# A change to a kernel

A Trainium2 kernel in Tile for eight cores. Each change is traced through the code before it is run; then its result is given, and at the end why.

## The inputs

From the reference program:

~~~python
kernel_name = 'mk_sandwich_d2_jaxref_r8_3f8e07'
~~~

The reference program's inputs, by name, type and shape, before any split over the cores:

~~~text
L0_attn_x: bfloat16 [1, 2048, 128]
L0_attn_w_qkv: bfloat16 [384, 128]
L0_attn_w_proj: bfloat16 [128, 128]
L0_attn_b_proj: bfloat16 [128]
L0_ffn_gate_w: bfloat16 [8, 128]
L0_ffn_expert_w: bfloat16 [8, 128, 128]
L1_attn_Wq: bfloat16 [128, 128]
L1_attn_bq: bfloat16 [128]
L1_attn_Wk: bfloat16 [128, 128]
L1_attn_bk: bfloat16 [128]
L1_attn_Wv: bfloat16 [128, 128]
L1_attn_bv: bfloat16 [128]
L1_attn_Wo: bfloat16 [128, 128]
L1_attn_bo: bfloat16 [128]
L1_ffn_w_router: bfloat16 [128, 8]
L1_ffn_w_gating: bfloat16 [128, 8]
L1_ffn_w_gate: bfloat16 [8, 128, 512]
L1_ffn_w_up: bfloat16 [8, 128, 512]
L1_ffn_w_down: bfloat16 [8, 512, 128]
~~~

## The kernel

This version passes the check below. Parts that the changes do not touch are left out, as marked.

~~~python
import heapq
import numpy as np
import concourse.bass as bass
import concourse.tile as tile
from concourse import mybir
F32 = mybir.dt.float32
BF16 = mybir.dt.bfloat16
U32 = mybir.dt.uint32
I32 = mybir.dt.int32
ALU = mybir.AluOpType
ACTF = mybir.ActivationFunctionType
AX = mybir.AxisListType
GROUP = [list(range(8))]
EPS = 1e-5
SCALE = 8.0 ** -0.5
L_LO, L_HI = 1e-20, 1e30
CHUNKS = [(0, 128), (128, 64), (192, 64)]
BIG = 1e30
def input_shard_spec():
    return {}
def kernel(tc: tile.TileContext, ins: dict, outs: list) -> None:
    nc = tc.nc
    out = outs[0]
    full = {k: v[tuple(slice(None) for _ in v.shape)] for k, v in ins.items()}
    K(nc, tc, full, out).run()
class Threads:
    def __init__(self):
        self.heap, self.n, self.now = [], 0, 0.0
    def spawn(self, gen, at=None):
        self.n += 1
        heapq.heappush(self.heap, (self.now if at is None else at, self.n, gen))
    def run(self):
        while self.heap:
            self.now, n, gen = heapq.heappop(self.heap)
            dt = next(gen, None)
            if dt is not None:
                heapq.heappush(self.heap, (self.now + dt, n, gen))
def drain(g):
    for _ in g:
        pass
class K:
    def __init__(self, nc, tc, ins, out):
        self.nc, self.tc, self.ins, self.out = nc, tc, ins, out
        self.open = 0
    def run(self):
        tc = self.tc
        with (
            tc.sbuf_pool(name="const", bufs=1) as self.cp,
            tc.sbuf_pool(name="work", bufs=2) as self.wp,
            tc.sbuf_pool(name="ptile", bufs=4) as self.pp,
            tc.sbuf_pool(name="hidden", bufs=4) as self.hp,
            tc.psum_pool(name="ps_s", bufs=2) as self.ps_s,
            tc.psum_pool(name="ps_o", bufs=2) as self.ps_o,
            tc.psum_pool(name="ps_m", bufs=2) as self.ps_m,
        ):
            self.body()
    def m_tile(self, shape, dt=F32):
        return self.ps_m.tile(shape, dt, name="misc")
    def slot(self, shape, dt=F32):
        while self.open >= 2:
            yield 0.1
        self.open += 1
        return self.m_tile(shape, dt)
    def rel(self):
        self.open -= 1
    def transpose_to(self, dst, src, eng=None):
        nc = self.nc
        n = src.shape[1]
        p = src.shape[0]
        t = self.m_tile([n, p], BF16)
        nc.tensor.transpose(t[:], src, self.ident[:p, :p])
        (eng or nc.vector).tensor_copy(dst, t[:])
    def rsqrt(self, v, name, eps=EPS):
        nc = self.nc
        p, n = v.shape[0], v.shape[1]
        r = self.wp.tile([128, n], F32, name=name)
        if eps is not None:
            ve = self.wp.tile([128, n], F32, name=name + "e")
            nc.gpsimd.tensor_scalar(ve[:p], v, eps, None, op0=ALU.add)
            v = ve[:p]
        nc.gpsimd.tensor_tensor(r[:p], v, self.mhalf[:p, 0:n], op=ALU.pow)
        return r
    def stats(self, src, tag):
        nc = self.nc
        p = src.shape[0]
        st = self.wp.tile([128, 6], F32, name="st" + tag)
        mv = self.wp.tile([128, 2], F32, name="mv" + tag)
        nc.vector.bn_stats(st[:p], src)
        nc.vector.bn_aggr(mv[:p], st[:p])
        return mv
    def col(self, name):
        return self.wp.tile([128, 1], F32, name=name)
    def cov2(self, a, b, tag):
        p = a.shape[0]
        junk = self.wp.tile([128, 128], F32, name="junk")
        c = self.col("cov" + tag)
        self.nc.vector.scalar_tensor_tensor(junk[:p], a, 2.0 / 128, b, op0=ALU.mult, op1=ALU.mult, accum_out=c[:p])
        return c
    def var_sum(self, va, ra, c2, vb, tag):
        nc = self.nc
        p = va.shape[0]
        t, v = self.col("vs" + tag), self.col("vt" + tag)
        nc.vector.tensor_scalar(t[:p], va, ra, c2, op0=ALU.mult, op1=ALU.add)
        nc.vector.tensor_scalar(v[:p], t[:p], ra, vb, op0=ALU.mult, op1=ALU.add)
        return v
    def body(self):
        nc, tc, ins, cp, wp = self.nc, self.tc, self.ins, self.cp, self.wp
        x = ins["L0_attn_x"]
        nc.scalar.preload_act_table_set("exp_and_others")
        xall = cp.tile([128, 16, 128], BF16, name="xall")
        xsrc = x[0].rearrange("(p t) c -> p t c", t=16)
        wqkv0 = cp.tile([128, 3, 128], BF16, name="wqkv0")
# ... lines 113 to 116 left out
        xo = cp.tile([128, 2, 128], BF16, name="xo")
# ... lines 118 to 127 left out
        dm32 = cp.tile([128, 16], F32, name="dm32")
# ... lines 129 to 133 left out
        self.rm32 = cp.tile([128, 8], F32, name="rm32")
        nc.scalar.dma_start(out=self.rm32[:], in_=rtab[bass.ds(pid, 1), :, :])
        ones = cp.tile([128, 512], BF16, name="ones")
# ... lines 137 to 139 left out
        self.ident = cp.tile([128, 128], BF16, name="ident")
        nc.gpsimd.affine_select(out=self.ident[:], in_=ones[:, 0:128], pattern=[[-1, 128]], compare_op=ALU.is_equal,
                                fill=0.0, base=0, channel_multiplier=1)
        self.mhalf = cp.tile([128, 4], F32, name="mhalf")
        nc.vector.memset(self.mhalf[:], -0.5)
        hm8 = cp.tile([128, 16], BF16, name="hm8")
        nc.gpsimd.affine_select(out=hm8[:], in_=ones[:, 0:16], pattern=[[-8, 16]], compare_op=ALU.is_ge,
                                fill=0.0, base=0, channel_multiplier=1)
        nc.gpsimd.affine_select(out=hm8[:], in_=hm8[:], pattern=[[8, 16]], compare_op=ALU.is_ge,
                                fill=0.0, base=7, channel_multiplier=-1)
        nc.gpsimd.tensor_tensor(hm8[:, 0:8], hm8[:, 0:8], hm8[:, 8:16], op=ALU.add)
        hm = cp.tile([128, 8, 128], BF16, name="hmask")
        nc.scalar.copy(hm[:], hm8[:, 0:8].unsqueeze(2).broadcast_to([128, 8, 128]))
        self.hmask = hm
        def transposed(src, name, act=False):
            n = src.shape[0]
            t = yield from self.slot([128, n], BF16)
            nc.tensor.transpose(t[:], src, self.ident[:n, :n])
            yield 0.45
            d = cp.tile([128, n], BF16, name=name)
            (nc.scalar.copy if act else nc.vector.tensor_copy)(d[:], t[:])
            self.rel()
            self.wt[name] = d
            yield 0.15
        def layer(tag, **kw):
            return dict(tag=tag, kT=cp.tile([128, 2048], BF16, name=f"kT{tag}"),
                        v=cp.tile([128, 16, 16, 9], BF16, name=f"v{tag}"),
                        qm=[cp.tile([128, 8, n], BF16, name=f"qm{tag}{c}") for c, (_, n) in enumerate(CHUNKS)], **kw)
        L0 = self.L0 = layer("0", wqT="wqT0", wkT="wkT0", wvT="wvT0", kb=None, qb=None)
        L1 = self.L1 = layer("1", wqT="wqT1", wkT="wkT1", wvT="wvT1", kb=None, qb=None)
        self.wt = {}
        self.ready = set()
        nc.scalar.copy(L0["v"][:, :, :, 8:9], ones[:, 0:256].rearrange("p (a b c) -> p a b c", a=16, c=1))
        xoT = cp.tile([128, 2, 128], BF16, name="xoT")
        def own(h, cs):
            xn = wp.tile([128, 128], BF16, name="xn")
            mv = self.stats(xo[:, h, :], "q")
            r = self.rsqrt(mv[:, 1:2], "rsq")
            yield 1.4
            nc.vector.tensor_scalar(xn[:], xo[:, h, :], mv[:, 0:1], r[:], op0=ALU.subtract, op1=ALU.mult)
            yield 0.35
            t = yield from self.slot([128, 128], BF16)
            nc.tensor.transpose(t[:], xn[:], self.ident[:])
            yield 0.25
            nc.vector.tensor_copy(xoT[:, h, :], t[:])
            self.rel()
            yield 0.25
            for c in cs:
                t0, n = CHUNKS[c]
                yield from self.make_q(L0, xoT[:, h, t0 - 128 * h:t0 - 128 * h + n], c, pool=(h == 1))
        def group(t0, n, early):
            mv = wp.tile([128, 4, 2], F32, name="mvx")
            st = wp.tile([128, 4, 6], F32, name="stx")
            for i in range(n):
                nc.vector.bn_stats(st[:, i], xall[:, t0 + i, :])
            for i in range(n):
                nc.vector.bn_aggr(mv[:, i, :], st[:, i])
            r = self.rsqrt(mv[:, 0:n, 1], "rsx")
            yield 0.42 * n + 1.0
            xh = wp.tile([128, 4, 128], BF16, name="xh")
# ... lines 200 to 207 left out
            xT = wp.tile([128, 4, 128], BF16, name="xT")
# ... lines 209 to 213 left out
        def load_w(name, shape, src, eng=None):
            t = cp.tile(shape, BF16, name=name)
            (eng or nc.sync).dma_start(out=t[:], in_=src)
            return t
        xoc = [xo[:, 0, :]]
        for c in (1, 2):
            t = cp.tile([64, 128], BF16, name=f"xo{c}")
            nc.sync.dma_start(out=t[:], in_=xo[64 * c - 64:64 * c, 1, :])
            xoc.append(t[:])
        self.xo = xoc
        wp0 = load_w("wp0", [128, 128], ins["L0_attn_w_proj"])
        bp0 = load_w("bp0", [1, 128], ins["L0_attn_b_proj"].unsqueeze(0))
        gw = load_w("gw", [8, 128], ins["L0_ffn_gate_w"])
        w1 = {k: load_w("w1" + k, [128, 128], ins["L1_attn_W" + k]) for k in "qkvo"}
        ew = load_w("ew", [128, 8, 128], ins["L0_ffn_expert_w"].rearrange("e f h -> f e h"))
        bo = load_w("bo", [1, 128], ins["L1_attn_bo"].unsqueeze(0))
        bcol = {}
        for k in "qk":
            t = cp.tile([128, 1], BF16, name="bcol" + k)
            nc.sync.dma_start(out=t[:], in_=ins["L1_attn_b" + k].unsqueeze(1))
            bcol[k] = t
        bv = load_w("bv", [128, 1], ins["L1_attn_bv"].unsqueeze(1))
        wrg = cp.tile([128, 2, 8], BF16, name="wrg")
        nc.sync.dma_start(out=wrg[:, 0, :], in_=ins["L1_ffn_w_router"])
        nc.sync.dma_start(out=wrg[:, 1, :], in_=ins["L1_ffn_w_gating"])
        wg = load_w("wg", [128, 8, 512], ins["L1_ffn_w_gate"].rearrange("e h f -> h e f"))
        wu = load_w("wu", [128, 8, 512], ins["L1_ffn_w_up"].rearrange("e h f -> h e f"))
        wd = load_w("wd", [128, 8, 4, 128], ins["L1_ffn_w_down"].rearrange("e (t p) h -> p e t h", p=128))
        self.w = dict(bp0=bp0, wrg=wrg, wg=wg, wu=wu, wd=wd)
        def proj(src, name):
            perm = self.perm[name]
            yield from transposed(src, name)
            r = {1: [self.wt[name]], 2: []}
            for a in range(2):
                d = cp.tile([64, 128], BF16, name=f"{name}h{a}")
                t = yield from self.slot([64, 128], BF16)
                nc.tensor.transpose(t[:], perm[:, a].rearrange("o p d -> o (p d)"), self.ident[:])
                yield 0.4
                nc.vector.tensor_copy(d[:], t[:])
                self.rel()
                yield 0.2
                r[2].append(d)
            self.wt[name] = r
        self.perm = {}
        def fills():
            self.rl = cp.tile([128, 6, 16], F32, name="rl")
            nc.gpsimd.memset(self.rl[:], 1.0)
            self.neg = cp.tile([128, 2], F32, name="neg")
            nc.gpsimd.memset(self.neg[:, 0:1], -1.0)
            nc.gpsimd.memset(self.neg[:, 1:2], -10.0)
            self.ident32 = cp.tile([128, 128], F32, name="ident32")
            nc.gpsimd.tensor_copy(self.ident32[:], self.ident[:])
            yield 1.0
            iota8 = cp.tile([128, 8], F32, name="iota8")
            nc.gpsimd.iota(iota8[:], pattern=[[1, 8]], base=0, channel_multiplier=0,
                           allow_small_or_imprecise_dtypes=True)
            self.iota8 = iota8
            self.pz = {}
            for n in (128, 64):
                for j in range(n // 16):
                    t = cp.tile([128, 16, n], BF16, name=f"pz{n}_{j}")
# ... lines 275 to 280 left out
            self.dmask = cp.tile([128, 16], BF16, name="dmask")
            nc.gpsimd.tensor_copy(self.dmask[:], dm32[:])
            for k in "qk":
                t32 = cp.tile([128, 1], F32, name="bcol32" + k)
                nc.gpsimd.tensor_copy(t32[:], bcol[k][:])
                L1[k + "b"] = t32
            for k, src in (("wpT", wp0), ("woT", w1["o"])):
                perm = cp.tile([128, 2, 8, 8], BF16, name="perm" + k)
                nc.gpsimd.tensor_copy(perm[:], src[:].rearrange("o (p a d) -> o a p d", a=2, d=8))
                self.perm[k] = perm
        def prep():
# ... lines 292 to 294 left out
            ewT = cp.tile([128, 8, 128], BF16, name="ewT")
# ... lines 296 to 308 left out
            bps = yield from self.slot([1, 128])
            nc.tensor.matmul(bps[:], lhsT=bv[:], rhs=self.wt["woT"][1][0][:], start=True, stop=True)
            yield 0.4
            bo1 = cp.tile([1, 128], BF16, name="bo1")
# ... lines 313 to 316 left out
        def center(c):
            n = CHUNKS[c][1]
            st = wp.tile([128, 6], F32, name="sto")
            mv = cp.tile([128, 2], F32, name=f"mvo{c}")
            nc.vector.bn_stats(st[:n], xoc[c])
            nc.vector.bn_aggr(mv[:n], st[:n])
            yield 0.6
            xc = cp.tile([128, 128], F32, name=f"xoc{c}")
            nc.vector.tensor_scalar(xc[:n], xoc[c], mv[:n, 0:1], None, op0=ALU.subtract)
            ve = cp.tile([128, 1], F32, name=f"vxe{c}")
            nc.vector.tensor_scalar(ve[:n], mv[:n, 1:2], EPS, None, op0=ALU.add)
            self.xoc[c], self.vxe[c], self.mx[c] = xc, ve, mv[:n, 0:1]
            yield 0.4
        def chain(*gens):
            for g in gens:
                yield from g
        self.every = [cp.tile([128, 8, n], BF16, name=f"every{c}") for c, (_, n) in enumerate(CHUNKS)]
        self.x2 = [None] * 3
        E = mybir.EngineType
        with tc.manual_schedule(engines={E.PE, E.Activation, E.DVE, E.Pool}):
            th = self.threads = Threads()
            th.spawn(chain(transposed(wqkv0[:, 1, :], "wkT0", True), transposed(wqkv0[:, 0, :], "wqT0", True),
                           transposed(wqkv0[:, 2, :], "wvT0", act=True)), 2.9)
            th.spawn(own(0, [0]), 3.7)
            for (t0, n), at in zip(groups, (2.4, 5.0, 8.5, 14.0, 20.0)):
                th.spawn(group(t0, n, t0 == 0), at)
            th.spawn(chain(own(1, [1, 2]), center(0), center(1), center(2)), 24.0)
            th.spawn(fills(), 6.0)
            th.spawn(prep(), 25.0)
            th.spawn(self.stream(), 5.0)
            th.run()
            rv = self.flag_value()
        with tc.If(rv > 0, preferred_fallthrough_block=False):
            self.safe()
    def safe(self):
        L0, L1 = self.L0, self.L1
        self.causal_bias()
        for c in range(3):
            keys = [(k, None) for k in range(16)]
            drain(self.att(L0, c, keys, shift=self.true_max(L0, c, keys)))
            drain(self.mid(c))
        for c in range(3):
            drain(self.att(L1, c, self.keys1(c), shift=self.true_max(L1, c, self.keys1(c))))
            drain(self.tail(c))
    def keys1(self, c):
        t0, n = CHUNKS[c]
        return [(k, None) for k in range(t0 // 16)] + [(t0 // 16 + j, j) for j in range(n // 16)]
    def causal_bias(self):
        nc, cp = self.nc, self.cp
        st = cp.tile([128, 8, 8, 16], BF16, name="cb")
        eq = cp.tile([128, 8, 8, 16], BF16, name="cbe")
        nc.gpsimd.memset(st[:], 0.0)
        nc.gpsimd.affine_select(out=st[:], in_=st[:], pattern=[[-16, 8], [0, 8], [-1, 16]], compare_op=ALU.is_ge,
                                fill=-BIG, base=0, channel_multiplier=1)
        nc.gpsimd.memset(eq[:], 1.0)
        nc.gpsimd.affine_select(out=eq[:], in_=eq[:], pattern=[[-16, 8], [0, 8], [-1, 16]], compare_op=ALU.is_equal,
                                fill=0.0, base=0, channel_multiplier=1)
        for j in range(8):
            nc.vector.tensor_tensor(eq[:, j], eq[:, j], self.rm32[:].unsqueeze(2).broadcast_to([128, 8, 16]),
                                    op=ALU.mult)
            nc.vector.tensor_tensor(st[:, j], st[:, j], eq[:, j], op=ALU.add)
        self.cb = st
    def true_max(self, L, c, keys):
        nc, wp = self.nc, self.wp
        n = CHUNKS[c][1]
        nm = wp.tile([128, 16], F32, name="tm")
        nc.vector.memset(nm[:n], -BIG)
        for i in range(0, len(keys), 4):
            part = keys[i:i + 4]
            k0 = part[0][0]
            for h in range(16):
# ... lines 388 to 392 left out
                if part[0][1] is not None:
                    j0 = part[0][1]
                    sb = self.cp.tile([128, 4, 128], F32, name="tmb")
# ... lines 396 to 398 left out
                m1 = wp.tile([128, 1], F32, name="tm1")
                nc.vector.tensor_reduce(m1[:n], src, axis=AX.XY, op=ALU.max)
                nc.vector.tensor_tensor(nm[:n, h:h + 1], nm[:n, h:h + 1], m1[:n], op=ALU.max)
        nb = wp.tile([128, 16], BF16, name="tmn")
        nc.vector.tensor_scalar(nb[:n], nm[:n], -1.0, None, op0=ALU.mult)
        t = self.m_tile([16, n], BF16)
        nc.tensor.transpose(t[:], nb[:n], self.ident[:n, :n])
        mT = wp.tile([16, n], BF16, name=f"tmT{n}")
        nc.vector.tensor_copy(mT[:], t[:])
        row = self.cp.tile([1, 16, n], BF16, name=f"tmrow{n}")
        for h in range(16):
            nc.sync.dma_start(out=row[:, h, :], in_=mT[h:h + 1, :])
        return row[:]
    def make_q(self, L, xT, c, pool=False):
        nc = self.nc
        n = CHUNKS[c][1]
        q = yield from self.slot([128, n])
        nc.tensor.matmul(q[:], lhsT=self.wt[L["wqT"]][:], rhs=xT, start=True, stop=True)
        yield 0.4
        qs = self.wp.tile([128, n], BF16, name=f"qs{n}")
        if L["qb"] is None:
            nc.vector.tensor_copy(qs[:], q[:])
        else:
            nc.vector.tensor_scalar(qs[:], q[:], L["qb"][:], None, op0=ALU.add)
        self.rel()
        if pool:
            yield 0.4
        (nc.gpsimd if pool else nc.vector).tensor_tensor(
            L["qm"][c][:], self.hmask[:, :, 0:n], qs[:].unsqueeze(1).broadcast_to([128, 8, n]), op=ALU.mult)
        self.ready.add(("q", L["tag"], c))
    def make_kv(self, L, kmov, vst, k0, early=False):
        nc = self.nc
        n = len(vst)
        k = yield from self.slot([128, 128 * n])
        nc.tensor.matmul(k[:], lhsT=self.wt[L["wkT"]][:], rhs=kmov, start=True, stop=True)
        yield 0.25 + 0.1 * n
        dst = L["kT"][:, 128 * k0:128 * (k0 + n)]
        if L["kb"] is None:
            (nc.scalar.copy if early else nc.vector.tensor_copy)(dst, k[:])
        else:
            nc.vector.tensor_scalar(dst, k[:], L["kb"][:], None, op0=ALU.add)
        self.rel()
        yield 0.1
        v = yield from self.slot([128, n, 128])
        for i in range(n):
            nc.tensor.matmul(v[:, i, :], lhsT=vst[i], rhs=self.wt[L["wvT"]][:], start=True, stop=True)
        for b in range(n):
            self.ready.add(("k", L["tag"], k0 + b))
        yield 0.26 * n + 0.2
        self.rel()
        (nc.scalar.copy if early else nc.vector.tensor_copy)(L["v"][:, k0:k0 + n, :, 0:8], v[:].rearrange("p a (h d) -> p a h d", d=8))
    def kv_from(self, L, c):
        nc = self.nc
        t0, n = CHUNKS[c]
        J = n // 16
        eb = self.cp.tile([128, J, 8, 16], BF16, name=f"eb{n}")
        nc.vector.tensor_copy(eb[:].rearrange("p j r c -> p r j c"),
                              self.every[c][:].rearrange("p r (j c) -> p r j c", c=16))
        yield 0.5
        for g in range(J // 4):
            kmov = eb[:, 4 * g:4 * g + 4].rearrange("p j r c -> p (j r c)")
            vst = [eb[:, 4 * g + i].rearrange("p r c -> p (r c)") for i in range(4)]
            yield from self.make_kv(L, kmov, vst, t0 // 16 + 4 * g)
            yield 0.5
    def stream(self):
        L0, L1 = self.L0, self.L1
        full0 = [(k, None) for k in range(16)]
        pend = []
        for L, c in ((L0, 0), (L0, 1), (L1, 0), (L0, 2), (L1, 1), (L1, 2)):
            yield from self.att(L, c, full0 if L is L0 else self.keys1(c), pend)
        while pend:
            pend.pop(0)()
            yield 0.3
    def att(self, L, c, keys, pend=None, shift=None):
# ... lines 473 to 476 left out
        nu = 2 // q
        hb = 8 // nu
        units = [(kb, j, u) for kb, j in keys for u in range(nu)]
        alone = pend is None
        if alone:
            pend = []
        box = []
        def pv(m, pt, kb, u):
            def go():
                if not box:
                    box.extend(self.ps_o.tile([128, 16 // q, 9 * q], F32, name="o") for _ in range(2))
                last = m == len(units) - 1
                for b in range(2):
                    for i in range(0, hb, q):
                        h = 8 * b + hb * u + i
                        for r in range(2):
                            p = slice(64 * r, 64 * r + 64)
                            nc.tensor.matmul(box[r][:, h // q],
                                             lhsT=pt[p, b, i:i + q, :].rearrange("p h q -> p (h q)"),
                                             rhs=L["v"][p, kb, h:h + q, :].rearrange("p h d -> p (h d)"),
                                             start=(m == 0 and b == 0 and i == 0),
                                             stop=(last and b == 1 and i + q == hb), skip_group_check=True)
                if last:
                    self.o = tuple(box)
                    if not alone:
                        self.threads.spawn(self.mid(c) if L is self.L0 else self.tail(c), self.threads.now + 0.2)
            return go
        mask = None
        for m, (kb, j, u) in enumerate(units):
            while not alone and not {("q", L["tag"], c), ("k", L["tag"], kb)} <= self.ready:
                yield 0.2
            s = self.ps_s.tile([128, 2, 512], F32, name="s")
            c0 = 16 * (j or 0)
            w = n - c0
            for b in range(2):
                p = slice(64 * b, 64 * b + 64)
                nc.tensor.matmul(s[:, b, 0:hb * w], lhsT=L["kT"][p, 128 * kb:128 * kb + 128],
                                 rhs=qm[p, hb * u:hb * u + hb, c0:n], start=True, stop=shift is None)
            if shift:
                for b in range(2):
                    nc.tensor.matmul(s[:, b, 0:hb * w], lhsT=self.ones[0:1, 0:128],
                                     rhs=shift[:, 8 * b + hb * u:8 * b + hb * u + hb, c0:n], start=False, stop=True)
            if mask:
                mask()
                mask = None
            if j is None:
                pt = self.pp.tile([128, 1024], BF16, name="pt")
                nc.scalar.activation(pt[:], s[:].rearrange("p u n -> p (u n)"), ACTF.Exp, scale=SCALE)
                pt = pt[:].rearrange("p (b h q) -> p b h q", b=2, q=n)
            else:
                pt = self.pz[n, j][:].rearrange("p (b h) q -> p b h q", b=2)[:, :, hb * u:hb * u + hb, :]
                nc.scalar.activation(pt[:, :, :, c0:n], s[:, :, 0:hb * w].rearrange("p b (h w) -> p b h w", w=w),
                                     ACTF.Exp, scale=SCALE)
                def mask(pt=pt, c0=c0):
                    dg = pt[:, :, :, c0:c0 + 16]
                    nc.vector.tensor_tensor(
                        dg, dg, self.dmask[:].unsqueeze(1).unsqueeze(1).broadcast_to([128, 2, hb, 16]), op=ALU.mult)
                if m == len(units) - 1:
                    mask()
                    mask = None
            pend.append(pv(m, pt, kb, u))
            while len(pend) > (2 if j is None else 3):
                pend.pop(0)()
            yield 2 * hb * w / 1200 + 0.06
        while alone and pend:
            pend.pop(0)()
    def attn_out(self, c, wname, brow, layer, box):
        nc, wp = self.nc, self.wp
        n = CHUNKS[c][1]
        o = self.o
        tag = f"{layer}"
        q = 128 // n
        H = 16 // q
        rl = self.rl[:, 3 * layer + c, 0:H]
        os = wp.tile([128, H, 9 * q], F32, name=f"os{n}" + tag)
        nc.vector.tensor_copy(os[:], o[0][:])
        nc.vector.tensor_tensor(os[:], os[:], o[1][:], op=ALU.add)
        on = wp.tile([128, H, 8], BF16, name=f"on{n}" + tag)
        for b in range(q):
            r = slice(b * n, b * n + n)
            nc.vector.reciprocal(rl[r], os[r, :, 9 * b + 8])
        for b in range(q):
            r = slice(b * n, b * n + n)
            nc.vector.tensor_tensor(on[r], os[r, :, 9 * b:9 * b + 8], rl[r].unsqueeze(2).broadcast_to([n, H, 8]),
                                    op=ALU.mult)
        yield 1.3
        onT = wp.tile([8 * H, 128], BF16, name=f"onT{n}" + tag)
        t = yield from self.slot([8 * H, 128], BF16)
        nc.tensor.transpose(t[:], on[:].rearrange("p h d -> p (h d)"), self.ident[:])
        yield 0.35
        nc.vector.tensor_copy(onT[:], t[:])
        self.rel()
        yield 0.3
        y = yield from self.slot([n, 128])
        for b in range(q):
            nc.tensor.matmul(y[:], lhsT=onT[:, b * n:b * n + n], rhs=self.wt[wname][q][b][:], start=(b == 0), stop=False)
        nc.tensor.matmul(y[:], lhsT=self.ones[0:1, 0:n], rhs=brow[:], start=False, stop=True)
        box.append(y)
        yield 0.4
    def tp(self, dst, src):
        t = yield from self.slot([src.shape[1], src.shape[0]], BF16)
        self.nc.tensor.transpose(t[:], src, self.ident[:src.shape[0], :src.shape[0]])
        yield 0.35
        self.nc.vector.tensor_copy(dst, t[:])
        self.rel()
        yield 0.25
    def picks(self, wt, n, xT, tag, box):
        nc = self.nc
        xe = self.cp.tile([128, 8, n], BF16, name=f"xe{n}" + tag)
# ... lines 586 to 598 left out
    def mid(self, c):
        nc, wp, tc = self.nc, self.wp, self.tc
# ... lines 601 to 608 left out
        t = wp.tile([128, 128], F32, name="m_t0")
        nc.vector.tensor_scalar(t[:n], y[:], mv[:n, 0:1], r[:n], op0=ALU.subtract, op1=ALU.mult)
        self.rel()
        xb = wp.tile([128, 128], BF16, name="m_xb")
        nc.vector.tensor_tensor(xb[:n], t[:n], self.xoc[c][:n], op=ALU.add)
        yield 0.6
        xT = wp.tile([128, n], BF16, name=f"m_xT{n}")
# ... lines 616 to 619 left out
        gs = wp.tile([128, 8], F32, name="gs")
        nc.vector.tensor_copy(gs[:n], gp[:])
        self.rel()
        mx = wp.tile([128, 8], F32, name="mx")
        nc.vector.max(mx[:n], gs[:n])
        ix = wp.tile([128, 8], U32, name="ix")
        nc.vector.max_index(ix[:n], mx[:n], gs[:n])
        ixf = wp.tile([128, 1], F32, name="ixf")
        nc.vector.tensor_copy(ixf[:n], ix[:n, 0:1])
        oh = wp.tile([128, 8], BF16, name="oh")
        nc.vector.tensor_scalar(oh[:n], self.iota8[:n], ixf[:n], None, op0=ALU.is_equal)
        yield 1.0
        xc = wp.tile([128, 128], F32, name="m_xc")
# ... lines 633 to 638 left out
        z = yield from self.slot([n, 128])
        nc.tensor.matmul(z[:], lhsT=xT[:], rhs=self.ident[:], start=True, stop=False)
        for e in range(8):
            nc.tensor.matmul(z[:], lhsT=xe[:, e, :], rhs=self.wt["ewT"][:, e, :], start=False, stop=(e == 7))
        yield 1.0
        mz = self.stats(z[:], "mc")
# ... lines 645 to 649 left out
        t2 = wp.tile([128, 128], F32, name="m_t2")
        nc.vector.tensor_scalar(t2[:n], z[:], mz[:n, 0:1], rc[:n], op0=ALU.subtract, op1=ALU.mult)
        self.rel()
        x2 = self.cp.tile([128, 128], F32, name=f"x2{c}")
        nc.vector.tensor_add(x2[:n], t2[:n], xc[:n])
        v2k = self.cp.tile([128, 1], F32, name=f"v2{c}")
        nc.gpsimd.tensor_copy(v2k[:n], v2[:n])
        self.x2[c] = (x2, v2k)
        yield 1.3
        xh3 = wp.tile([128, 128], BF16, name="m_xh3")
        nc.vector.tensor_scalar(xh3[:n], x2[:n], rd[:n], None, op0=ALU.mult)
        yield 0.3
        x3T = wp.tile([128, n], BF16, name=f"x3T{n}")
        yield from self.tp(x3T[:], xh3[:n])
        self.gather(self.every[c], x3T, "R p f -> S p R f")
        yield from self.make_q(self.L1, x3T[:], c)
        yield 1.5
        yield from self.kv_from(self.L1, c)
    def gather(self, every, mine, pat):
        tc = self.tc
        with tc.collective(replica_groups=GROUP, shared_outs=[every[:]], sems=1) as cc:
            (recv,) = cc.sems
            inc = cc.remote_dma_broadcast_einops(every[:], mine[:], remote_sem=recv, repeat=pat)
            cc.wait_inc(recv, inc, acquire=[every[:]])
    def flag(self):
        nc, cp = self.nc, self.cp
        le = cp.tile([128, 96], F32, name="le")
        good = cp.tile([128, 96], F32, name="good")
        rl = self.rl[:].rearrange("p a b -> p (a b)")
        nc.vector.tensor_scalar(le[:], rl, 1.0 / L_LO, None, op0=ALU.is_le)
        nc.vector.scalar_tensor_tensor(good[:], rl, 1.0 / L_HI, le[:], op0=ALU.is_ge, op1=ALU.mult)
        f = cp.tile([128, 1], F32, name="flag1")
        nc.vector.tensor_reduce(f[:], good[:], axis=AX.X, op=ALU.min)
        self.flag8 = cp.tile([128, 8, 1], F32, name="flag8")
        self.gather(self.flag8, f, "R p f -> S p R f")
    def flag_value(self):
        nc, cp = self.nc, self.cp
        mn = cp.tile([128, 1], F32, name="flagm")
        nc.vector.tensor_reduce(mn[:], self.flag8[:].rearrange("p r f -> p (r f)"), axis=AX.X, op=ALU.min)
        bd = cp.tile([128, 1], BF16, name="flagb")
        nc.vector.tensor_scalar(bd[:], mn[:], 0.5, None, op0=ALU.is_lt)
        cnt = self.m_tile([1, 1])
        nc.tensor.matmul(cnt[:], lhsT=bd[:], rhs=self.ones[:, 0:1], start=True, stop=True)
        fl = cp.tile([1, 1], I32, name="flagi")
        nc.vector.tensor_copy(fl[:], cnt[:])
        return nc.values_load(fl[:], min_val=0, max_val=128)
    def tail(self, c):
        nc, wp, w = self.nc, self.wp, self.w
# ... lines 698 to 701 left out
        yield from self.attn_out(c, "woT", w["bo1"], 1, box)
        y = box.pop()
        mv = self.stats(y[:], "ta")
        r = self.rsqrt(mv[:n, 1:2], "rsta")
# ... lines 706 to 709 left out
        t = wp.tile([128, 128], F32, name="t_t0")
        nc.vector.tensor_scalar(t[:n], y[:], mv[:n, 0:1], r[:n], op0=ALU.subtract, op1=ALU.mult)
        self.rel()
        x3 = wp.tile([128, 128], F32, name="t_x3")
# ... lines 714 to 716 left out
        yield 1.3
        xh = wp.tile([128, 128], BF16, name="t_xh")
        nc.vector.tensor_scalar(xh[:n], x3[:n], rb[:n], None, op0=ALU.mult)
        yield 0.3
        xT = wp.tile([128, n], BF16, name=f"t_xT{n}")
        yield from self.tp(xT[:], xh[:n])
        x3m = wp.tile([128, 128], F32, name="t_x3m")
        nc.gpsimd.tensor_scalar(x3m[:n], x3[:n], self.mx[c], None, op0=ALU.add)
        rp = yield from self.slot([n, 2, 8])
        nc.tensor.matmul(rp[:].rearrange("p a e -> p (a e)"), lhsT=xT[:], rhs=w["wrg"][:], start=True, stop=True)
        if end:
            first = self.gate_up(xT, n, 0, "wg", None), self.gate_up(xT, n, 2, "wg", None)
        yield 0.3
        nm = wp.tile([128, 2], F32, name="nm")
        nc.vector.tensor_reduce(nm[:n], rp[:], axis=AX.X, op=ALU.max)
        nms = wp.tile([128, 2], F32, name="nms")
        nc.vector.tensor_tensor(nms[:n], nm[:n], self.neg[:n], op=ALU.mult)
        yield 0.4
        er = wp.tile([128, 2, 8], F32, name="er")
        ss = wp.tile([128, 2], F32, name="ss")
        for i, sc in ((0, 1.0), (1, 10.0)):
            nc.scalar.activation(er[:n, i, :], rp[:, i, :], ACTF.Exp, bias=nms[:n, i:i + 1], scale=sc,
                                 accum_out=ss[:n, i:i + 1])
        self.rel()
        yield 0.5 if end else 1.4
        cw = wp.tile([128, 8], F32, name="cw")
        cwb = wp.tile([128, 8], BF16, name="cwb")
        cs, sp, den, w3 = self.col("cs"), self.col("sp"), self.col("den"), self.col("w3")
        if end:
            nc.vector.tensor_tensor(cwb[:n], er[:n, 0, :], er[:n, 1, :], op=ALU.mult)
        nc.vector.scalar_tensor_tensor(cw[:n], er[:n, 0, :], 1.0, er[:n, 1, :], op0=ALU.mult, op1=ALU.mult,
                                       accum_out=cs[:n])
        nc.vector.tensor_scalar(sp[:n], ss[:n, 0:1], ss[:n, 1:2], 1e-9, op0=ALU.mult, op1=ALU.mult)
        nc.vector.tensor_add(den[:n], cs[:n], sp[:n])
        nc.vector.tensor_scalar(w3[:n], den[:n], den[:n], EPS if end else 4 * EPS, op0=ALU.mult, op1=ALU.mult)
        yield 0.2
        if end:
            yield from self.experts_end(xT, n, cwb, first, box)
        else:
            yield from self.experts(xT, n, cw, box)
        acc = box.pop()
        ma = self.stats(acc, "tc")
        r = self.rsqrt(ma[:n, 1:2], "rstc", w3[:n])
        yield 1.4
        t2 = wp.tile([128, 128], F32, name="t_t2")
        nc.vector.tensor_scalar(t2[:n], acc, ma[:n, 0:1], r[:n], op0=ALU.subtract, op1=ALU.mult)
        fin = wp.tile([n, 128], BF16, name=f"fin{n}")
        nc.vector.tensor_add(fin[:], t2[:n], x3m[:n])
        yield 0.3
        eo = self.cp.tile([n, 8, 128], BF16, name=f"eo{c}")
# ... lines 767 to 770 left out
    def gate_up(self, xT, n, e0, wk, gu):
        if gu is None:
            gu = self.ps_s.tile([128, 2, 512], F32, name="s")
        b = 0 if wk == "wg" else 1
        for i in range(2):
            for f in range(4):
                k = 4 * i + f
                self.nc.tensor.matmul(gu[:, b, n * k:n * k + n], lhsT=self.w[wk][:, e0 + i, 128 * f:128 * f + 128],
                                      rhs=xT[:] if b == 0 else xT[:, e0 + i, :], start=True, stop=True)
        return gu
    def experts_end(self, xT, n, cwb, first, box):
        nc, wp, w = self.nc, self.wp, self.w
        gus = list(first)
        ths = []
        def silu(p):
            th = self.hp.tile([128, 512], BF16, name="th512")
            nc.scalar.activation(th[:], gus[p][:, 0, :], ACTF.Silu)
            ths.append(th)
# ... lines 789 to 794 left out
        def down(p):
            for i in range(2):
                for f in range(4):
                    k = 4 * i + f
                    nc.tensor.matmul(yT[:], lhsT=w["wd"][:, 2 * p + i, f, :], rhs=hts[p][:, n * k:n * k + n],
                                     start=(p == 0 and k == 0), stop=(p == 3 and k == 7))
        for p in range(2):
            self.gate_up(xe, n, 2 * p, "wu", gus[p])
        for p in range(4):
            yield 0.5
            hT = self.hp.tile([128, 512], BF16, name="hT512")
            nc.vector.tensor_tensor(hT[:], ths[p][:], gus[p][:, 1, :], op=ALU.mult)
            hts.append(hT)
            if p < 2:
                gus.append(self.gate_up(xT, n, 2 * p + 4, "wg", None))
                silu(p + 2)
                self.gate_up(xe, n, 2 * p + 4, "wu", gus[p + 2])
# ... lines 812 to 815 left out
        ys = wp.tile([128, n], BF16, name="ys")
        y32 = wp.tile([128, n], F32, name="y32")
# ... lines 818 to 820 left out
        acc = yield from self.slot([n, 128])
        nc.tensor.transpose(acc[:], y32[:], self.ident32[:])
        yield 0.4
        box.append(acc[:])
    def experts(self, xT, n, cw, box):
        nc, wp, w = self.nc, self.wp, self.w
        blocks = [(e, f) for e in range(8) for f in range(4)]
        per = 256 // n
        accs = [None]
        hts = {}
        def add(e, ye):
            acc2 = wp.tile([128, 128], F32, name="t_acc")
            if accs[-1] is None:
                nc.vector.tensor_scalar(acc2[:n], ye, cw[:n, e:e + 1], None, op0=ALU.mult)
            else:
                nc.vector.scalar_tensor_tensor(acc2[:n], ye, cw[:n, e:e + 1], accs[-1][:n], op0=ALU.mult,
                                               op1=ALU.add)
            accs.append(acc2)
        todo = []
        def flush():
            for e in todo:
                ye = yield from self.slot([n, 128])
                for f in range(4):
                    nc.tensor.matmul(ye[:], lhsT=hts.pop((e, f)), rhs=w["wd"][:, e, f, :], start=(f == 0),
                                     stop=(f == 3))
                yield 0.6
                add(e, ye[:])
                self.rel()
        for b in range(0, 32, per):
            gu = yield from self.slot([128, 2, 256])
            g, u = gu[:, 0, :], gu[:, 1, :]
            for dst, wk in ((g, "wg"), (u, "wu")):
                for i, (e, f) in enumerate(blocks[b:b + per]):
                    nc.tensor.matmul(dst[:, n * i:n * i + n], lhsT=w[wk][:, e, 128 * f:128 * f + 128],
                                     rhs=xT[:], start=True, stop=True)
            yield 0.1
            th = wp.tile([128, 256], BF16, name="th256")
            hT = self.hp.tile([128, 256], BF16, name="hT256")
            nc.scalar.activation(th[:], g, ACTF.Tanh, scale=0.5)
            yield 0.9
            gg = wp.tile([128, 256], BF16, name="gg256")
            nc.vector.scalar_tensor_tensor(gg[:], th[:], 1.0, g, op0=ALU.add, op1=ALU.mult)
            nc.vector.tensor_tensor(hT[:], gg[:], u, op=ALU.mult)
            self.rel()
            for i, ef in enumerate(blocks[b:b + per]):
                hts[ef] = hT[:, n * i:n * i + n]
            yield 0.2
            yield from flush()
# ... lines 869 to 871 left out
        yield 0.2
        box.append(accs[-1][:n])
~~~

## The check

Each version is built for the chip and then run in the instruction-level simulator with its race detector on. The run must end, and the outputs must be finite and agree with the reference within bounds. A version can fail by a data race, a semaphore race, a deadlock, NaN or inf, wrong values, a read of memory that it has not written, or a refusal by the build. The simulator fills memory that was never written with NaN and refuses most reads of bytes that still belong to an earlier tile. Tile gives a tile its slot at its first write; tiles of one tag take their slots in the order in which the code first writes them, while other ready work may be reordered; a deadlock over slots is found when the kernel is built.

## Change 1, to the kernel above

~~~diff
--- before.py
+++ after.py
@@ -23,25 +23,93 @@
     out = outs[0]
     full = {k: v[tuple(slice(None) for _ in v.shape)] for k, v in ins.items()}
     K(nc, tc, full, out).run()
+def width(ap):
+    n = 1
+    for d in ap.shape[1:]:
+        n *= d
+    return n
+def estimate(eng, op, args, kw):
+    out = kw.get("out", args[0] if args else None)
+    if out is None or not hasattr(out, "shape"):
+        return 0.1
+    n = width(out)
+    if eng == "tensor":
+        if op == "transpose":
+            return 0.03 + out.shape[1] / 1200
+        if kw["lhsT"].shape[0] <= 64 and kw["rhs"].shape[0] == 64:
+            return 0.035 if n <= 18 else 0.08 + n / 2000
+        return 0.02 + n / 1500
+    if eng == "scalar":
+        return 0.055 + n / 1200
+    if eng == "vector":
+        if op in ("bn_stats", "tensor_reduce"):
+            n = width(args[1])
+        return 0.13 + n / 960
+    if eng == "gpsimd":
+        if kw.get("op") == ALU.pow:
+            return 0.35 + 0.16 * n
+        return 0.18 + n / (1000 if op == "memset" else 500)
+    return 0.0
+class Engine:
+    def __init__(self, eng, name, sched):
+        self.eng, self.name, self.sched = eng, name, sched
+    def __getattr__(self, op):
+        f = getattr(self.eng, op)
+        if not callable(f) or op.startswith("remote") or op in ("partition_id", "dma_start"):
+            return f
+        def call(*args, **kw):
+            self.sched.traced(self.name, estimate(self.name, op, args, kw))
+            return f(*args, **kw)
+        return call
+class Core:
+    def __init__(self, nc, sched):
+        self.nc = nc
+        for name in ("tensor", "vector", "scalar", "gpsimd"):
+            setattr(self, name, Engine(getattr(nc, name), name, sched))
+    def __getattr__(self, k):
+        return getattr(self.nc, k)
 class Threads:
     def __init__(self):
-        self.heap, self.n, self.now = [], 0, 0.0
+        self.heap, self.n, self.now, self.cur, self.last = [], 0, 0.0, 0.0, None
+        self.free = dict.fromkeys(("tensor", "vector", "scalar", "gpsimd"), 0.0)
+    def traced(self, eng, cost):
+        start = max(self.free[eng], self.cur + (0.15 if self.last not in (None, eng) else 0.0))
+        self.cur = self.free[eng] = start + cost
+        self.last = eng
+    def fork(self):
+        self.cur, self.last = self.now, None
     def spawn(self, gen, at=None):
         self.n += 1
         heapq.heappush(self.heap, (self.now if at is None else at, self.n, gen))
     def run(self):
         while self.heap:
             self.now, n, gen = heapq.heappop(self.heap)
+            assert self.now < 1000
+            self.fork()
             dt = next(gen, None)
-            if dt is not None:
-                heapq.heappush(self.heap, (self.now + dt, n, gen))
+            if dt is None:
+                continue
+            if isinstance(dt, At):
+                at = max(dt.t, self.now)
+            elif dt == 0:
+                at = self.now
+            elif self.last is None:
+                at = self.now + dt
+            else:
+                at = self.cur + (0.05 if self.last == "scalar" else 0.15)
+            heapq.heappush(self.heap, (at, n, gen))
+class At:
+    def __init__(self, t):
+        self.t = t
 def drain(g):
     for _ in g:
         pass
 class K:
     def __init__(self, nc, tc, ins, out):
-        self.nc, self.tc, self.ins, self.out = nc, tc, ins, out
-        self.open = 0
+        self.threads = Threads()
+        self.nc, self.tc, self.ins, self.out = Core(nc, self.threads), tc, ins, out
+        self.slots = [0.0, 0.0]
+        self.exps = [0.0]
     def run(self):
         tc = self.tc
         with (
@@ -57,12 +125,13 @@
     def m_tile(self, shape, dt=F32):
         return self.ps_m.tile(shape, dt, name="misc")
     def slot(self, shape, dt=F32):
-        while self.open >= 2:
-            yield 0.1
-        self.open += 1
+        while not self.slots or self.slots[0] > self.threads.now:
+            yield At(max(self.threads.now + 0.1, self.slots[0] if self.slots else 0.0))
+        self.slots.pop(0)
         return self.m_tile(shape, dt)
     def rel(self):
-        self.open -= 1
+        self.slots.append(self.threads.cur)
+        self.slots.sort()
     def transpose_to(self, dst, src, eng=None):
         nc = self.nc
         n = src.shape[1]
@@ -168,7 +237,7 @@
         L0 = self.L0 = layer("0", wqT="wqT0", wkT="wkT0", wvT="wvT0", kb=None, qb=None)
         L1 = self.L1 = layer("1", wqT="wqT1", wkT="wkT1", wvT="wvT1", kb=None, qb=None)
         self.wt = {}
-        self.ready = set()
+        self.ready = {}
         nc.scalar.copy(L0["v"][:, :, :, 8:9], ones[:, 0:256].rearrange("p (a b c) -> p a b c", a=16, c=1))
         xoT = cp.tile([128, 2, 128], BF16, name="xoT")
         def own(h, cs):
@@ -241,6 +310,8 @@
         wd = load_w("wd", [128, 8, 4, 128], ins["L1_ffn_w_down"].rearrange("e (t p) h -> p e t h", p=128))
         self.w = dict(bp0=bp0, wrg=wrg, wg=wg, wu=wu, wd=wd)
         def proj(src, name):
+            while name not in self.perm:
+                yield 0.3
             perm = self.perm[name]
             yield from transposed(src, name)
             r = {1: [self.wt[name]], 2: []}
@@ -334,7 +405,7 @@
         self.x2 = [None] * 3
         E = mybir.EngineType
         with tc.manual_schedule(engines={E.PE, E.Activation, E.DVE, E.Pool}):
-            th = self.threads = Threads()
+            th = self.threads
             th.spawn(chain(transposed(wqkv0[:, 1, :], "wkT0", True), transposed(wqkv0[:, 0, :], "wqT0", True),
                            transposed(wqkv0[:, 2, :], "wvT0", act=True)), 2.9)
             th.spawn(own(0, [0]), 3.7)
@@ -350,6 +421,7 @@
             self.safe()
     def safe(self):
         L0, L1 = self.L0, self.L1
+        self.threads.now, self.slots = float("inf"), [0.0, 0.0]
         self.causal_bias()
         for c in range(3):
             keys = [(k, None) for k in range(16)]
@@ -425,7 +497,7 @@
             yield 0.4
         (nc.gpsimd if pool else nc.vector).tensor_tensor(
             L["qm"][c][:], self.hmask[:, :, 0:n], qs[:].unsqueeze(1).broadcast_to([128, 8, n]), op=ALU.mult)
-        self.ready.add(("q", L["tag"], c))
+        self.ready["q", L["tag"], c] = self.threads.cur + 0.1
     def make_kv(self, L, kmov, vst, k0, early=False):
         nc = self.nc
         n = len(vst)
@@ -438,12 +510,13 @@
         else:
             nc.vector.tensor_scalar(dst, k[:], L["kb"][:], None, op0=ALU.add)
         self.rel()
-        yield 0.1
+        tk = self.threads.cur + 0.1
+        yield 0
         v = yield from self.slot([128, n, 128])
         for i in range(n):
             nc.tensor.matmul(v[:, i, :], lhsT=vst[i], rhs=self.wt[L["wvT"]][:], start=True, stop=True)
         for b in range(n):
-            self.ready.add(("k", L["tag"], k0 + b))
+            self.ready["k", L["tag"], k0 + b] = tk
         yield 0.26 * n + 0.2
         self.rel()
         (nc.scalar.copy if early else nc.vector.tensor_copy)(L["v"][:, k0:k0 + n, :, 0:8], v[:].rearrange("p a (h d) -> p a h d", d=8))
@@ -499,12 +572,16 @@
                 if last:
                     self.o = tuple(box)
                     if not alone:
-                        self.threads.spawn(self.mid(c) if L is self.L0 else self.tail(c), self.threads.now + 0.2)
+                        self.threads.spawn(self.mid(c) if L is self.L0 else self.tail(c),
+                                       self.threads.cur + 0.2)
             return go
-        mask = None
+        mask, th = None, self.threads
         for m, (kb, j, u) in enumerate(units):
-            while not alone and not {("q", L["tag"], c), ("k", L["tag"], kb)} <= self.ready:
-                yield 0.2
+            while not alone:
+                at = [self.ready.get(k) for k in (("q", L["tag"], c), ("k", L["tag"], kb))]
+                if None not in at and max(at) <= th.now:
+                    break
+                yield At(th.now + 0.1 if None in at else max(at))
             s = self.ps_s.tile([128, 2, 512], F32, name="s")
             c0 = 16 * (j or 0)
             w = n - c0
@@ -517,8 +594,11 @@
                     nc.tensor.matmul(s[:, b, 0:hb * w], lhsT=self.ones[0:1, 0:128],
                                      rhs=shift[:, 8 * b + hb * u:8 * b + hb * u + hb, c0:n], start=False, stop=True)
             if mask:
+                cur = th.cur, th.last
+                th.fork()
                 mask()
                 mask = None
+                th.cur, th.last = cur
             if j is None:
                 pt = self.pp.tile([128, 1024], BF16, name="pt")
                 nc.scalar.activation(pt[:], s[:].rearrange("p u n -> p (u n)"), ACTF.Exp, scale=SCALE)
@@ -534,10 +614,12 @@
                 if m == len(units) - 1:
                     mask()
                     mask = None
+            self.exps.append(th.cur)
+            th.fork()
             pend.append(pv(m, pt, kb, u))
             while len(pend) > (2 if j is None else 3):
                 pend.pop(0)()
-            yield 2 * hb * w / 1200 + 0.06
+            yield At(self.exps[-2])
         while alone and pend:
             pend.pop(0)()
     def attn_out(self, c, wname, brow, layer, box):
@@ -662,8 +744,9 @@
         x3T = wp.tile([128, n], BF16, name=f"x3T{n}")
         yield from self.tp(x3T[:], xh3[:n])
         self.gather(self.every[c], x3T, "R p f -> S p R f")
+        at = self.threads.now + 1.7
         yield from self.make_q(self.L1, x3T[:], c)
-        yield 1.5
+        yield At(at)
         yield from self.kv_from(self.L1, c)
     def gather(self, every, mine, pat):
         tc = self.tc
@@ -720,7 +803,7 @@
         yield 0.3
         xT = wp.tile([128, n], BF16, name=f"t_xT{n}")
         yield from self.tp(xT[:], xh[:n])
-        x3m = wp.tile([128, 128], F32, name="t_x3m")
+        x3m = self.cp.tile([128, 128], F32, name=f"t_x3m{c}")
         nc.gpsimd.tensor_scalar(x3m[:n], x3[:n], self.mx[c], None, op0=ALU.add)
         rp = yield from self.slot([n, 2, 8])
         nc.tensor.matmul(rp[:].rearrange("p a e -> p (a e)"), lhsT=xT[:], rhs=w["wrg"][:], start=True, stop=True)
@@ -739,9 +822,9 @@
                                  accum_out=ss[:n, i:i + 1])
         self.rel()
         yield 0.5 if end else 1.4
-        cw = wp.tile([128, 8], F32, name="cw")
+        cw = wp.tile([128, 8], F32, name=f"cw{c}")
         cwb = wp.tile([128, 8], BF16, name="cwb")
-        cs, sp, den, w3 = self.col("cs"), self.col("sp"), self.col("den"), self.col("w3")
+        cs, sp, den, w3 = self.col("cs"), self.col("sp"), self.col("den"), self.col(f"w3{c}")
         if end:
             nc.vector.tensor_tensor(cwb[:n], er[:n, 0, :], er[:n, 1, :], op=ALU.mult)
         nc.vector.scalar_tensor_tensor(cw[:n], er[:n, 0, :], 1.0, er[:n, 1, :], op0=ALU.mult, op1=ALU.mult,
@@ -829,7 +912,7 @@
         accs = [None]
         hts = {}
         def add(e, ye):
-            acc2 = wp.tile([128, 128], F32, name="t_acc")
+            acc2 = wp.tile([128, 128], F32, name=f"t_acc{n}")
             if accs[-1] is None:
                 nc.vector.tensor_scalar(acc2[:n], ye, cw[:n, e:e + 1], None, op0=ALU.mult)
             else:
@@ -854,8 +937,8 @@
                     nc.tensor.matmul(dst[:, n * i:n * i + n], lhsT=w[wk][:, e, 128 * f:128 * f + 128],
                                      rhs=xT[:], start=True, stop=True)
             yield 0.1
-            th = wp.tile([128, 256], BF16, name="th256")
-            hT = self.hp.tile([128, 256], BF16, name="hT256")
+            th = wp.tile([128, 256], BF16, name=f"th256{n}")
+            hT = self.hp.tile([128, 256], BF16, name=f"hT256{n}")
             nc.scalar.activation(th[:], g, ACTF.Tanh, scale=0.5)
             yield 0.9
             gg = wp.tile([128, 256], BF16, name="gg256")
~~~

### Trace

1. The diff, in order.
 - `width`, `estimate`, `Engine`, `Core`: a proxy over the four engines that charges an estimated time before forwarding each call. No buffers.
 - `Threads`: engine clocks `free`, cursor `cur`, `last`. A numeric `yield` becomes "resume at `cur` + 0.05 or 0.15"; `At(t)` resumes at t.
 - `slot`/`rel`: the counter becomes a list of two free times; PSUM tag "misc", bufs=2.
 - `ready`: a set becomes a dict of times.
 - `proj` waits for `self.perm[name]`.
 - `safe` sets `now` to inf and `slots` to two zeros.
 - `make_q`, `make_kv`: ready times; `yield 0` before the V slot.
 - `att`: readiness wait, mask bookkeeping, `yield At(self.exps[-2])`, spawn at `cur + 0.2`.
 - `mid`: `At(at)` after the gather.
 - Tags: `t_x3m{c}` (const pool), `cw{c}`, `w3{c}`, `t_acc{n}`, `th256{n}`, `hT256{n}`.

2. Does the proxy break any visible call? `estimate` reads `args[0]` or `kw["out"]`. `preload_act_table_set("exp_and_others")` has a string without `shape`, so 0.1 is returned. `bn_stats(st, src)` and `tensor_reduce(f, good, ...)` give `args[1]` positionally. Every printed `matmul` names `lhsT` and `rhs`. `dma_start` and `partition_id` bypass the wrapper. `nc.sync` and `nc.values_load` go through `Core.__getattr__`, and the collective uses `tc`, which is untouched. The printed calls are all accepted; calls in the omitted lines are not visible.

3. Does `run` handle its cases? `next(gen, None)` ending gives None and `continue`. `At` is defined after `Threads` but looked up at run time. The heap key (time, n) is unique per generator, so generators are never compared. `exps` starts as [0.0], so after one append `exps[-2]` exists.

4. Can two holders share a PSUM misc slot in the wrong order? `slots` starts with two entries, each `slot` pops one, each `rel` appends one: at most two open, as with `open >= 2`. In `make_kv` the V release precedes its copy (`self.rel()` then the copy), but both lie in one step with no yield between, so the copy is issued before any later thread can take the slot. The holder's reader is therefore ahead of the next writer in program order, and Tile supplies the wait.

5. Does `safe` loop for ever under `drain`? There `now` is inf; `fork` can set `cur` to inf, so `rel` appends inf. The test `self.slots[0] > self.threads.now` is inf > inf, which is False. It would spin only with an empty list, meaning a third open slot, the same condition that made `open >= 2` spin. The printed releases balance: `make_q` 1/1, `make_kv` 2/2, `attn_out` leaves `y`, released by `mid` or `tail`.

6. Is V read before it is written? `ready["k", ...]` is set after the V matmuls, but the copy into `L["v"]` comes one yield later. Take n=4: the matmuls cost 4 × (0.02 + 128/1500) = 0.42 and end at some Vend; the copy's step is at Vend + 0.15. Unit m of that key is issued later; its score matmuls queue on the same tensor clock, so the end of its exp satisfies E_m ≥ Vend + 2 × 0.336 + 0.15 + 0.055 + 1024/1200, about Vend + 1.73.
 First trip after a stall: `At(E_{m-1})` lies in the past, so unit m+1 is immediate. Then `At(E_m)` gives unit m+2. `pend` keeps two (three when diagonal), so the PV of unit m is issued no earlier than unit m+2, at ≥ E_m. A narrow diagonal unit (w=16) has smaller terms but keeps the 0.15 plus matmul and exp time, still above Vend + 0.15.
 Last trip: L1 chunk 2, keys 12 to 15. PV 12 goes out with unit 15 and the rest in the final loop. The copy precedes the read each time.

7. Does the new spacing reorder the "o" banks? `ps_o` has bufs=2 and one chunk uses both. The previous chunk's last PV is issued at an early unit of the next chunk and spawns `mid` at PV end + 0.2, while the next chunk's first PV goes out one unit later, perhaps about 0.9 after it. So the new PV can be issued before `os` reads the old banks. The tensor queue would then wait for the vector queue.
 Is there a cycle? That needs a vector op issued before the `os` read that depends on a tensor op Y issued after the new PV. Y's estimated end lies beyond the new scores and PV, hence well past old PV end + 0.05, and its consumer resumes at Y's end + 0.15, after the spawn time. A mask depends on scores also queued after the old PV, plus an exp, so it comes later still or depends on scores before the new PV. No cycle appears in the printed order, provided the omitted first lines of `mid` go straight on to `attn_out`.

8. Score banks and pt. Unit m+2 needs the s slot of unit m, whose exp is already issued. pt has 4 buffers with at most three pending PVs, so the fourth-back PV is already issued. Mask save and restore touches only clocks.

9. Names missing when a thread arrives? `proj` now waits for `self.perm`, which `fills` sets under "wpT" and "woT". `mid(0)` needs `wt["wpT"]`, `wt["ewT"]` and `self.xoc`. It starts after 32 units, at least 32 × 0.9 after 5.0, while `prep` starts at 25 and `center` follows 24. The tensor clock costs about 1.23 per unit (0.67 scores + 16 × 0.035), which pushes `mid(0)` to about 45 or more. `prep` is partly omitted; the margin looks adequate but is not proven.

10. New tags. `x3m` lives across `experts`, so one const tile per chunk removes a two-slot constraint; the Pool op writes it before `fin` reads it. `t_acc{n}` gives chunk 0 (n=128) and chunk 1 (n=64) their own two slots, `accs[-1]` and `acc2`. `th256{n}` and `hT256{n}` likewise separate the two tails. Shapes and operand memories are unchanged, and growth is a few KiB per partition.

11. `group` threads share "mvx" and "xh" with bufs=2. Three overlapping would make the third `bn_stats` on the vector queue wait on a later reader. Spawns at 2.4, 5.0 and 8.5, with about 3.5 per group before its `xh`, leave the first finished near 6 or 7. The omitted lines of `fills` decide the Pool backlog, so this cannot be closed fully.

12. `At(at)` after the gather affects issue time only; `cc.wait_inc(recv, inc, acquire=[every[:]])` still orders the reads.

13. Weighing: no printed line yields a wrong value or unordered access. The residual risk is a build deadlock or missing name from the new interleaving. The riskiest new access is the PV read of `L["v"]`, closed by `yield At(self.exps[-2])` with the two-deep `pend`. The forecast is a pass.

Verdict before the run: it passes the check (chance of passing: 69 in 100).

### Result

The version passed the check.

## Why change 1 passed

A near version deadlocked:

~~~text
concourse.bass_interp.DeadlockException: Deadlock detected!
Tile t_acc_3569 (needed by I-3570, InstTensorScalarPtr from kernel.py::62) is waiting for a slot of tag 't_acc' (without tag= or offset=, a tile's tag is its name) of pool 'work' (bufs=2); all of that tag's slots are held by t_acc_3499, t_acc_3547.
Tile misc_3576 (needed by I-3577, InstMatmult from kernel.py::62) is waiting for a slot of tag 'misc' (without tag= or offset=, a tile's tag is its name) of pool 'ps_m' (bufs=2); all of that tag's slots are held by misc_3558, misc_3571.
If the tiles on a line above must be live at the same time, raise bufs= for their tag or give some of them another tag.
[cut]
~~~

From that version to this one:

~~~diff
--- before.py
+++ after.py
@@ -804,5 +804,5 @@
         xT = wp.tile([128, n], BF16, name=f"t_xT{n}")
         yield from self.tp(xT[:], xh[:n])
-        x3m = wp.tile([128, 128], F32, name="t_x3m")
+        x3m = self.cp.tile([128, 128], F32, name=f"t_x3m{c}")
         nc.gpsimd.tensor_scalar(x3m[:n], x3[:n], self.mx[c], None, op0=ALU.add)
         rp = yield from self.slot([n, 2, 8])
@@ -823,7 +823,7 @@
         self.rel()
         yield 0.5 if end else 1.4
-        cw = wp.tile([128, 8], F32, name="cw")
+        cw = wp.tile([128, 8], F32, name=f"cw{c}")
         cwb = wp.tile([128, 8], BF16, name="cwb")
-        cs, sp, den, w3 = self.col("cs"), self.col("sp"), self.col("den"), self.col("w3")
+        cs, sp, den, w3 = self.col("cs"), self.col("sp"), self.col("den"), self.col(f"w3{c}")
         if end:
             nc.vector.tensor_tensor(cwb[:n], er[:n, 0, :], er[:n, 1, :], op=ALU.mult)
@@ -913,5 +913,5 @@
         hts = {}
         def add(e, ye):
-            acc2 = wp.tile([128, 128], F32, name="t_acc")
+            acc2 = wp.tile([128, 128], F32, name=f"t_acc{n}")
             if accs[-1] is None:
                 nc.vector.tensor_scalar(acc2[:n], ye, cw[:n, e:e + 1], None, op0=ALU.mult)
@@ -938,6 +938,6 @@
                                      rhs=xT[:], start=True, stop=True)
             yield 0.1
-            th = wp.tile([128, 256], BF16, name="th256")
-            hT = self.hp.tile([128, 256], BF16, name="hT256")
+            th = wp.tile([128, 256], BF16, name=f"th256{n}")
+            hT = self.hp.tile([128, 256], BF16, name=f"hT256{n}")
             nc.scalar.activation(th[:], g, ACTF.Tanh, scale=0.5)
             yield 0.9
~~~

The tightest place is two overlapping `experts` threads, presumably for chunks 0 (n=128) and 1 (n=64); the line that sets `end`, and so sends a chunk to `experts_end` instead, is not printed. `add` reads `accs[-1]` and writes a new `acc2`, so a chain's last accumulator stays live until its own next `add`. One chain fits in the two 'work' slots: old and new. Two interleaved chains under one tag need three: two live accumulators and the next one.

The near version had `name="t_acc"`. Its message says `t_acc_3569` waits while `t_acc_3499` and `t_acc_3547` hold both slots. They must be one per chain, because within one chain the `add` that writes the second reads the first and so frees it. The waiting `add` would free only its own predecessor; the other slot is freed by the other chain's next `add` (or, after its final one, by the reads in `tail`), issued later. The misc line fits this: `misc_3558`, numbered before the stuck `add`, is likely the `ye` that it reads, and `misc_3571`, numbered after it, likely has its reader queued behind it; together they block `misc_3576`.

Here `name=f"t_acc{n}"` gives n=128 and n=64 two slots each. The repair also splits `t_x3m`, `cw`, `w3`, `th256` and `hT256`; the message does not name them, so the run does not show which of those splits were needed as well. The kernel before the change shared `t_acc` too; its fixed numeric yields likely kept the two chains from interleaving there. The rule comes from the message and the code: tiles live at once in one tag need a slot each. The build found the cycle, so the near version gave no program; a simulator pass settles nothing about the chip.

The trace in hindsight. The forecast was right, but the reasons were only partly the real ones. Step 10 came nearest: it saw that `t_acc{n}` gives each chunk "their own two slots", yet never counted the three that one shared tag would need. Step 13 rightly left a build deadlock as the residual risk, but it put the weight on the PV read of `L["v"]`, while the near run broke on `t_acc`. Step 5 is too broad in "The printed releases balance": the release of `bps` in `prep` is not printed, and no printed line releases `acc` from `experts_end`. Step 11 names the wrong instruction: `bn_stats` writes `st`, which `bn_aggr` reads at once, so the third `bn_aggr`, the first writer of `mvx`, is what would wait. Step 1 is too broad in "A numeric `yield` becomes": zero resumes at `now`, and with `last` None at `now + dt`. The counts 0.42, 1.73, 32 units and 1.23 recount correctly. Step 7 rested on the first lines of `mid`, step 9 on `prep`, step 11 on `fills` and a guessed 3.5 with group sizes unprinted. The pass settles those doubts for the build and simulator only.

To carry over. When a change to issue timing lets two generators that each carry a running accumulator overlap, count the live tiles of their shared tag across both, plus the one being written, against `bufs`.
